# A change to a kernel

A Trainium2 kernel in raw Bass. Each change is traced through the code before it is run; then its result is given, and at the end why.

## The inputs

From the reference program:

~~~python
kernel_name = 'mk_gps_d1_gnn_r8_4ab911'
~~~

The reference program's inputs, by name, type and shape:

~~~text
x: float32 [1250, 1024]
src: int32 [20000]
dst: int32 [20000]
L0_gnn_W: float32 [1024, 1024]
L0_gnn_a: float32 [1, 2048]
L0_mix_proj_mat: float32 [64, 128]
L0_mix_wq: float32 [1024, 1024]
L0_mix_bq: float32 [1024]
L0_mix_wk: float32 [1024, 1024]
L0_mix_bk: float32 [1024]
L0_mix_wv: float32 [1024, 1024]
L0_mix_bv: float32 [1024]
L0_mix_wo: float32 [1024, 1024]
L0_mix_bo: float32 [1024]
L0_mix_ln1_g: float32 [1024]
L0_mix_ln1_b: float32 [1024]
L0_mix_w1: float32 [1024, 512]
L0_mix_b1: float32 [512]
L0_mix_w2: float32 [512, 1024]
L0_mix_b2: float32 [1024]
L0_mix_ln2_g: float32 [1024]
L0_mix_ln2_b: float32 [1024]
L0_ffn_w_gate: float32 [512, 1024]
L0_ffn_w_up: float32 [512, 1024]
L0_ffn_w_down: float32 [1024, 512]
~~~

## The kernel

This version passes the check below. Parts that the changes do not touch are left out, as marked.

~~~python
from contextlib import ExitStack
import concourse.bass as bass
import numpy as np
from concourse import mybir
ALU = mybir.AluOpType
ACT = mybir.ActivationFunctionType
AX = mybir.AxisListType
F32 = mybir.dt.float32
F32R = mybir.dt.float32r
BF16 = mybir.dt.bfloat16
FP16 = mybir.dt.float16
I32 = mybir.dt.int32
U16 = mybir.dt.uint16
N, D = 1250, 1024
E = 20000
T = 125
# ... lines 17 to 22 stand in the diff
HOT = 3
FF = 512
HEADS, DH, KMAP = 16, 64, 128
PAIRS = HEADS // 2
LN_EPS = 1e-5
GNN_EPS = 1e-5
SLOPE = 0.1
FLT_MAX = 3.4028234e38
# ... lines 31 to 34 left out
H_EXT = D + 2
H_COLS = H_EXT // 3
def f32(ap):
    return ap.bitcast(F32)
SIZES = {F32: 4, F32R: 4, I32: 4, BF16: 2, FP16: 2, U16: 2}
class Place:
    def __init__(self, nc, base, size):
        self.nc, self.at, self.end = nc, base, base + size
    def put(self, name, shape, dt):
        tensor = self.nc.alloc_sbuf_tensor_at(name, shape, dt, offset=self.at)
        self.at += (int(np.prod(shape[1:])) * SIZES[dt] + 31) // 32 * 32
        assert self.at <= self.end, name
        return tensor
class Core:
    def __init__(self, nc, stack, inputs, out):
        self.nc, self.stack, self.inp, self.out = nc, stack, inputs, out
        self.sems = []
        self.waits_passed = nc.alloc_semaphore(name="waits_passed")
        self.x_in = self.keep("x_in", [T, 2, D], F32)
        self.x_loaded = [nc.alloc_semaphore(name=f"x_loaded{i}") for i in range(2)]
        self.x_base = 0
        self.x_tiles = inputs["x"].rearrange("(i p) n -> i p n", p=T)
    def move(self, queue, out, rows_in, sem):
        queue.dma_start(out[0:T16], rows_in[0:T16]).then_inc(sem, 16)
        queue.dma_start(out[T16:T], rows_in[T16:T]).then_inc(sem, 16)
    def load_x(self, sp, i, slot):
        self.move(sp, self.x_in[:, slot, :], self.x_tiles[bass.ds(i, 1)].rearrange("a p n -> p (a n)"), self.x_loaded[slot])
    def wait_x(self, engine, i, slot):
        engine.wait_ge(self.x_loaded[slot], self.x_base + MOVED + MOVED // 2 * (i - slot))
# ... lines 64 to 77 left out
    def wo_lo(self, dve, k):
        hi, lo = self.wo_parts(k)
# ... lines 80 to 89 left out
    def sem(self, name):
        self.sems.append(self.nc.alloc_semaphore(name=name))
        return self.sems[-1]
# ... lines 93 to 96 left out
    def keep(self, name, shape, dt):
        return self.stack.enter_context(self.nc.sbuf_tensor(name, shape, dt))
def spread(vector, rows):
    return vector.rearrange("(a n) -> a n", a=1).to_broadcast([rows, vector.shape[0]])
def count_and_second_norm(core):
    nc, inp = core.nc, core.inp
    x2_hi, x2_lo = core.x2_hi, core.x2_lo
    with ExitStack() as ctx:
        over_hi, over_first_lo, over_lo, over_keys = core.late_hi(), core.early_lo(), core.late_lo(), core.keys_place()
        def ps(name, shape):
            return ctx.enter_context(nc.psum_tensor(name, shape, F32))
# ... lines 108 to 123 left out
        junk = over_lo.put("junk", [T, D], BF16)
# ... lines 125 to 158 left out
        s_z = core.sem("z4_ready")
# ... lines 160 to 234 left out
        def _(act):
# ... lines 236 to 256 left out
            def affine(i):
                if i >= 2:
                    act.wait_ge(s_lo, i - 1)
                for k in range(K8):
# ... lines 261 to 264 left out
                    last = act.activation(x2[:, i % 2, k, :], p_t[:, k // 4, (k % 4) * T:(k % 4 + 1) * T], ACT.Identity,
                                          scale=g, bias=b)
# ... lines 267 to 288 left out
        def _(dve):
# ... lines 290 to 326 left out
            def keep_lo(i):
                dve.wait_ge(s_hi, i + 1)
                cols = slice(i * T, (i + 1) * T)
                dve.tensor_tensor(x2_lo[:, :, cols], x2[:, i % 2], f32(x2_hi[:, :, cols]), ALU.subtract).then_inc(s_lo, 1)
            with dve.register("chunks_done") as done, dve.register("first_chunk") as r0, dve.register("past_chunk") as r1:
                dve.reg_mov(done, 0)
                def tile_onehots(t):
                    first, past = groups_of(dve, t, (r0, r1))
                    with dve.Fori(first, past, HOT) as g:
                        before = dve.snap(done, min_val=0, max_val=NT * (CHUNKS + HOT))
                        for j in range(HOT):
                            dve.wait_ge(s_used, before + j + 1)
                            at = bass.ds(g + j, 1)
# ... lines 340 to 358 left out
        def _(pe):
            ident = core.ident
# ... lines 361 to 379 left out
            def transposes(i):
                pe.wait_ge(s_z, i + 1)
# ... lines 382 to 390 left out
            with pe.register("chunks_done") as done, pe.register("first_chunk") as r0, pe.register("past_chunk") as r1:
                pe.reg_mov(done, 0)
                def count_tile(t):
# ... lines 394 to 397 left out
                    first, past = groups_of(pe, t, (r0, r1))
# ... lines 399 to 406 left out
                    for n, (a, w) in enumerate(THIRDS):
# ... lines 408 to 411 left out
                pe.transpose(p_cols[:, 0:COLUMN_COUNT], core.vectors[:], ident[0:COLUMN_COUNT, 0:COLUMN_COUNT]).then_inc(s_vt, 1)
# ... lines 413 to 416 left out
def attend_over_edges(core):
    nc, inp = core.nc, core.inp
# ... lines 419 to 440 stand in the diff
        s_z = core.sem("scores_ready")
        s_y = core.sem("leaky_ready")
        s_e = core.sem("edge_exp_ready")
        s_a = core.sem("edge_weights_ready")
        s_ahi = core.sem("a_hi_ready")
        s_alo = core.sem("a_lo_ready")
        s_o = core.sem("attended_in_psum")
# ... lines 448 to 450 left out
        s_hp = core.sem("above_zero_ready")
        s_elu = core.sem("elu_ready")
# ... lines 453 to 462 stand in the diff
        def _(sp):
            def load_counts(i):
                core.move(sp, counts[:, i % SLOTS], core.counts_dram[i], s_cnt[i % SLOTS])
# ... lines 466 to 472 stand in the diff
                core.load_wo(sp, k)
            sp.wait_ge(core.attention_stored, 16 * PAIRS)
            for p in range(2):
                core.load_attention(sp, p, p)
            for i in range(NT):
                if i + SLOTS < NT:
                    sp.wait_ge(s_a, parts_of(i))
                    load_counts(i + SLOTS)
                if i < NT - 1:
                    store(i)
# ... lines 483 to 493 stand in the diff
            def add_x(i):
                pool.wait_ge(s_elu, i + 1)
                pool.wait_ge(s_xb, i + 1)
                if i >= 2:
                    pool.wait_ge(s_st[i % 2], MOVED * (i // 2))
                pool.tensor_tensor(gnn[:, i % 2, :], high[:].rearrange("p a n -> p (a n)")[:, 0:D], x_in[:, i % 2, :],
                                   ALU.add).then_inc(s_gnn, 1)
            weights_lo(1)
            pool.wait_ge(s_b2, MOVED)
# ... lines 503 to 506 left out
                add_x(i)
            add_b2(NT - 1)
# ... lines 509 to 547 stand in the diff
            core.wo_hi(act, 0)
            elu_parts(NT - 2)
        @block.vector
        def _(dve):
# ... lines 552 to 577 stand in the diff
                dve.tensor_scalar(rsum[:, 0:1], p_o[0:T, i % 2, 2, D - 2 * H_COLS:D - 2 * H_COLS + 1], GNN_EPS, None,
                                  ALU.add).then_inc(s_rs, 1)
                dve.wait_ge(s_rs, 2 * i + 1)
                dve.reciprocal(rsum[:, 1:2], rsum[:, 0:1]).then_inc(s_rs, 1)
                dve.wait_ge(s_rs, 2 * i + 2)
                dve.tensor_scalar(low[:], p_o[0:T, i % 2, :, 0:H_COLS], rsum[:, 1:2], 0.0, ALU.mult, ALU.min).then_inc(s_m, 1)
            def elu_sum(i):
# ... lines 585 to 599 stand in the diff
            core.attention_lo(dve, 0)
            core.wo_lo(dve, 0)
            elu_parts(NT - 2)
# ... lines 603 to 632 stand in the diff
COLUMNS = ["L0_mix_ln1_g", "L0_mix_ln1_b", "L0_mix_bk", "L0_mix_bv", "L0_mix_bq", "L0_mix_ln2_g", "L0_mix_ln2_b",
           "L0_mix_b1"]
COLUMN_AT = {name: slice(n * K8, n * K8 + (FF // 128 if name == "L0_mix_b1" else K8)) for n, name in enumerate(COLUMNS)}
COLUMN_COUNT = COLUMN_AT["L0_mix_b1"].stop
STEPS = 5
CHUNK = 2 * T
V_GROUPS = [(0, 3), (3, 3), (6, 4)]
def linear_attention_and_node_features(core):
    nc, inp = core.nc, core.inp
    x2_hi, x2_lo = core.x2_hi, core.x2_lo
    with ExitStack() as ctx:
        early_lo, late_hi, late_lo, keys = core.early_lo(), core.late_hi(), core.late_lo(), core.keys_place()
        w_in, w_hi, w_lo = core.mix_in, core.mix_hi, core.mix_lo
        h_hi, h_lo, gnn_w_hi, gnn_w_lo = core.h_hi, core.h_lo, core.w_hi, core.w_lo
# ... lines 647 to 657 left out
        whole = late_hi.put("whole_turns", [128, 2, 512], F32)
        part = late_hi.put("part_turn", [128, 2, 512], F32)
        away = whole
        cs = late_hi.put("cos_sin", [128, 2, 1024], F32)
        cs_hi = late_hi.put("cos_sin_hi", [128, 2, 1024], F32R)
        cs_lo = late_hi.put("cos_sin_lo", [128, 2, 1024], F32R)
        kv_t = late_lo.put("kv_t", [128, 4, 128], F32)
# ... lines 665 to 671 stand in the diff
        p_tr = banks[:, 3].rearrange("p (b t) -> p b t", b=4)
        PIECES = 12
        TERNARY_AT = {5: range(0, 3), 6: range(3, 6), 7: range(6, 9), 8: range(9, 12)}
        TURNS_AT = ((0, 1), (0, 6), (1, 3))
        LAST_PAIR = PAIRS - 1
        x_in = core.x_in
        over_values, over_keys, over_in, over_x2 = core.values_place(), core.keys_place(), core.in_place(), core.x2_rest()
# ... lines 679 to 697 stand in the diff
            return k if k < len(w_raw) else k - len(w_raw)
        def lows_done(engine, k):
            engine.wait_ge(s_gwlo, k + 1)
# ... lines 701 to 729 left out
        s_a = core.sem("a_loaded")
# ... lines 731 to 742 left out
        s_sc = core.sem("weight_scale_step")
        s_tern = core.sem("ternary_step")
# ... lines 745 to 751 stand in the diff
            rows = D * 128 // weight.shape[1]
            return weight[part * rows:(part + 1) * rows, :].rearrange("(a p) n -> p a n", p=128)
        def in_slot(n):
            return f_in[:, n % 2, :].rearrange("p (a n) -> p a n", a=1 if n % PIECES < 8 else 2)
        block = ctx.enter_context(nc.Block())
        def done(j, k):
            return 2 * STEPS * j + k + 1
        def slot_free(engine, sem, j, k):
            if isinstance(j, int) and j == 0 and k < 2:
                return
            engine.wait_ge(sem, 2 * STEPS * j + k - 1)
# ... lines 763 to 779 left out
        def _(sp):
# ... lines 781 to 783 left out
            for p in range(2):
                sp.wait_ge(core.counts_stored[p], MOVED * NT // 2)
                core.load_x(sp, p, p)
            def store(j):
                sp.wait_ge(s_atk, STEPS * j + STEPS)
                sp.dma_start(core.attn_dram[bass.ds(j * 128, 128), :], attn_t[:]).then_inc(s_st, 16)
# ... lines 790 to 794 left out
            def store_piece(n):
                sp.wait_ge(s_wk, n + 1)
                which, part = divmod(n, 4)
                sp.dma_start(core.ternary_dram[which][:, part * D:(part + 1) * D], turned[:, n % 2, :]).then_inc(s_tst[n % 2], 16)
            def load_w(k):
                sp.dma_start(w_raw[raw_slot(k)], inp["L0_gnn_W"][k * 128:(k + 1) * 128, :]).then_inc(s_gw[raw_slot(k)], 16)
            for k in range(3):
                sp.wait_ge(s_wlo[k], PAIRS)
# ... lines 803 to 813 left out
            core.move(sp, a_lr, inp["L0_gnn_a"].to_broadcast([T, 2 * D]), s_a)
            sp.wait_ge(s_xt, 3)
            core.load_x(sp, 4, 0)
            store(LAST_PAIR)
            for i in range(4, NT + 3):
# ... lines 819 to 828 stand in the diff
            pool.memset(half_pi[:], HALF_PI).then_inc(s_zero, 1)
            def split_lo(which, j):
                pool.wait_ge(s_whi[which], j + 1)
                pool.tensor_tensor(w_lo[which][:], w_in[which][:], f32(w_hi[which][:]), ALU.subtract).then_inc(s_wlo[which], 1)
            def keep_lo(j, k):
                pool.wait_ge(s_cshi, done(j, k))
                pool.tensor_tensor(full(cs_lo, k), full(cs, k), f32(full(cs_hi, k)), ALU.subtract).then_inc(s_cslo[0], 1)
            pool.wait_ge(s_proj, 32)
            pool.tensor_scalar(proj[:], proj[:], 1.0 / (DH ** 0.5 * 2 * 3.141592653589793), None, ALU.mult).then_inc(s_prep, 1)
# ... lines 838 to 840 left out
            pool.tensor_tensor(proj_lo[:], proj[:], f32(proj_hi[:]), ALU.subtract).then_inc(s_prep, 1)
            pool.wait_ge(s_prep, 3)
            for n, half in enumerate((proj_lo, proj_hi)):
                pool.tensor_tensor(proj_both[:, n], f32(half[:, 0]), f32(half[:, 1]), ALU.add).then_inc(s_prep, 1)
            def load_piece(n):
                pool.dma_start(in_slot(n), piece(n % PIECES)).then_inc(s_f[n % 2], 16)
# ... lines 847 to 866 left out
            pool.wait_ge(s_at, STEPS * PAIRS)
            pool.memset(f32(h_hi[:, :, D:D + 1]), 1.0).then_inc(s_ones, 1)
            pool.memset(f32(h_hi[:, :, D + 1:]), 0.0).then_inc(s_ones, 1)
            lows_done(pool, 7)
            pool.memset(f32(h_lo[:, :, D:]), 0.0).then_inc(s_ones, 1)
            pool.tensor_copy(core.ident_b[:], core.ident[:]).then_inc(s_ib, 1)
# ... lines 873 to 883 left out
        def _(act):
# ... lines 885 to 950 left out
            def keep_turned(n):
                act.wait_ge(s_wt, n + 1)
                if n >= 2:
                    act.wait_ge(s_tst[n % 2], 16 * (n // 2))
                act.activation(turned[:, n % 2, :].rearrange("p (b t) -> p b t", b=8), p_wt[:], ACT.Copy).then_inc(s_wk, 1)
            def keep_xt_hi(i):
                act.wait_ge(s_xt, i + 1)
                if i >= 2:
                    act.wait_ge(s_h, i - 1)
                act.activation(xt_hi[i % 2][:].rearrange("p (a k) t -> p a (k t)", a=2), p_xt(i)[:, :, 0:4 * T],
                               ACT.Copy).then_inc(s_thi, 1)
# ... lines 962 to 1067 left out
            keep_xt_hi(3)
# ... lines 1069 to 1071 left out
            magnitudes(6, 7)
            keep_xt_hi(4)
            normalise(5)
# ... lines 1075 to 1088 stand in the diff
                a, w = THIRDS[n]
                dve.wait_ge(s_kqhi, 6 * j + (3 if which == QUERY else 0) + n + 1)
                if which == QUERY:
                    for h in range(2):
                        head, other = slice(h * DH, (h + 1) * DH), slice((1 - h) * DH, (2 - h) * DH)
                        last = dve.scalar_tensor_tensor(q_both[other, h, a:a + w], p_w[head, n, 0:w], bias[which][head, bass.ds(j, 1)],
                                                        f32(q_both[head, h, a:a + w]), ALU.add, ALU.subtract)
                    last.then_inc(s_qlo, 1)
                else:
                    dve.scalar_tensor_tensor(k_lo[:, a:a + w], p_w[:, n, 0:w], bias[which][:, bass.ds(j, 1)], f32(k_hi[:, a:a + w]),
                                             ALU.add, ALU.subtract).then_inc(s_klo, 1)
            def keep_v(j, group):
                first, count = V_GROUPS[group]
                dve.wait_ge(s_trhi, 4 * j + group + 1)
                dve.tensor_tensor(v_both[:, first:first + count, :, 1], p_tr[0:T, 0:count, :].rearrange("p i (h d) -> p i h d", h=2),
                                  f32(v_both[:, first:first + count, :, 0]), ALU.subtract).then_inc(s_trlo, 1)
            def add_kv(j):
                dve.wait_ge(s_kvs, 2 * j + 1)
                dve.scalar_tensor_tensor(kv_sum[:], p_tr[:, :, 0:DH], 1.0 / KMAP, kv_sum[:], ALU.mult, ALU.add).then_inc(s_kvs, 1)
# ... lines 1108 to 1113 left out
            def add_attention(j, c):
                dve.wait_ge(s_atc, STEPS * j + c + 1)
                for h in range(2):
                    head, other = slice(h * DH, (h + 1) * DH), slice((1 - h) * DH, (2 - h) * DH)
                    here = attn_t[head, c * CHUNK:(c + 1) * CHUNK]
                    last = dve.tensor_tensor(here, here, p_at(c)[other, h * CHUNK:(h + 1) * CHUNK], ALU.add)
                last.then_inc(s_atk, 1)
            def phases(j, k):
                dve.wait_ge(s_p, done(j, k))
                slot_free(dve, s_cs, j, k)
                dve.tensor_scalar(flat(whole, k), flat(p_p, k), MAGIC, -MAGIC, ALU.add, ALU.add).then_inc(s_whole, 1)
                dve.wait_ge(s_whole, done(j, k))
                dve.tensor_tensor(flat(part, k), flat(p_p, k), flat(whole, k), ALU.subtract).then_inc(s_part, 1)
            def keep_lo(j, k):
                dve.wait_ge(s_cshi, done(j, k))
                dve.tensor_tensor(full(cs_lo, k), full(cs, k), f32(full(cs_hi, k)), ALU.subtract).then_inc(s_cslo[1], 1)
            def low_of_w(k):
                dve.wait_ge(s_gwhi, k + 1)
                dve.tensor_tensor(gnn_w_lo[:, k, :], w_raw[raw_slot(k)], f32(gnn_w_hi[:, k, :]), ALU.subtract).then_inc(s_gwlo, 1)
# ... lines 1133 to 1161 left out
            def ternary_piece(n):
                which = n // 4
                scale = w_scale[:, which:which + 1]
# ... lines 1165 to 1234 left out
            dve.wait_ge(s_a, MOVED)
            keep_h(0)
            add_attention(j, 2)
            keep_lo(j, 9)
            keep_xt_lo(2)
            add_attention(j, 3)
# ... lines 1241 to 1247 stand in the diff
                if i == 5:
                    dve.wait_ge(s_tot, 1)
                    dve.tensor_reduce(w_scale[:], p_tot[:, 0:PIECES].rearrange("p (w q) -> p w q", w=3), AX.X, ALU.add).then_inc(s_sc, 1)
                    dve.wait_ge(s_sc, 1)
                    dve.tensor_scalar(core.w_mean[:], w_scale[:], 1.0 / (FF * D), 1e-5, ALU.mult, ALU.max).then_inc(s_sc, 1)
                    dve.wait_ge(s_sc, 2)
                    dve.reciprocal(w_scale[:], core.w_mean[:]).then_inc(s_sc, 1)
# ... lines 1255 to 1260 stand in the diff
                a, w = THIRDS[n]
                if first == 0:
                    pe.wait_ge(s_wlo[which], j + 1)
                for k in range(first, past):
                    for m, (left, right) in enumerate(((w_lo, x2_hi), (w_hi, x2_lo), (w_hi, x2_hi))):
                        last = pe.matmul(p_w[:, n, 0:w], left[which][:, k, :], right[:, k, a:a + w],
                                         start=(k == 0 and m == 0), stop=(k == K8 - 1 and m == 2))
                if past == K8:
                    last.then_inc(s_prod, 1)
            def value_run(j, n, first=0, past=K8):
# ... lines 1271 to 1313 left out
            def accumulate_kv(j, k):
# ... lines 1315 to 1319 left out
                hi, lo = keys_view(cs_hi, k % 2), keys_view(cs_lo, k % 2)
# ... lines 1321 to 1382 left out
            def products(i):
                pe.wait_ge(s_tlo, i + 1)
                pe.wait_ge(s_hdone, i - 1)
                at = dict(zip(TURNS_AT, TERNARY_AT.get(i - 1, ())))
# ... lines 1387 to 1394 left out
            def turn(n):
# ... lines 1396 to 1399 left out
                for b in range(8):
                    at = b if n < 8 else b % 2 * 4 + b // 2
# ... lines 1402 to 1478 left out
            transposes(3)
            first_products(2, range(half, K8))
# ... lines 1481 to 1486 stand in the diff
    W1_PARTS = K8 // 2
    F4 = FF // 128
    g2, b2c = core.cols[:, COLUMN_AT["L0_mix_ln2_g"]], core.cols[:, COLUMN_AT["L0_mix_ln2_b"]]
    b1c = core.cols[:, COLUMN_AT["L0_mix_b1"]]
    with ExitStack() as ctx:
        def sb(name, shape, dt=F32):
            return ctx.enter_context(nc.sbuf_tensor(name, shape, dt))
        raw, at_in = core.raw, core.at_in
        w_rest = sb("wo_rest", [128, 2, K8 - 1, D], F32R)
        core.wo_parts = lambda k: (core.wo_first[:, 0], core.wo_first[:, 1]) if k == 0 else (w_rest[:, 0, k - 1], w_rest[:, 1, k - 1])
# ... lines 1497 to 1501 left out
        junk = sb("junk6", [T, D], BF16)
        small = sb("small6", [T, 4])
        rsum = sb("last_row_sum", [T, 2])
        p_o = [core.psum[:, 0:2], core.psum[:, 6:8]]
# ... lines 1506 to 1509 left out
        low = x1[:, 8:10].rearrange("p a n -> p (a n)")[:, 0:3 * H_COLS].rearrange("p (a n) -> p a n", a=3)
        high = x1[:, 6:8].rearrange("p a n -> p (a n)")[:, 0:3 * H_COLS].rearrange("p (a n) -> p a n", a=3)
        gnn = x1[:, 5]
# ... lines 1513 to 1521 left out
        s_alo = core.at_lo_ready
# ... lines 1523 to 1528 left out
        s_z = core.sem("first_z7_ready")
        s_xn = core.sem("xn6_ready")
        s_xb = core.sem("xn_plus_bo_ready")
        s_o = core.sem("wo_product_done")
# ... lines 1533 to 1557 left out
        def _(act):
# ... lines 1559 to 1570 left out
            def stats(i):
# ... lines 1572 to 1575 left out
                act.activation(junk[:], x1[:, i, :], ACT.Square, bias=core.negmean[:, col],
                               accum_out=core.var[:, col]).then_inc(s_stat, 1)
# ... lines 1578 to 1616 left out
        def _(dve):
            def add(i):
# ... lines 1619 to 1624 left out
                dve.scalar_tensor_tensor(x1[:, i, :].rearrange("p (b n) -> p b n", b=2), p_o[i % 2][0:T], 1.0,
                                         xn[:, i % 2].rearrange("p (b n) -> p b n", b=2), ALU.mult, ALU.add,
                                         accum_out=core.mean[:, i:i + 1]).then_inc(s_x1, 1)
# ... lines 1628 to 1706 left out
        def sb(name, shape, dt=F32):
            return ctx.enter_context(nc.sbuf_tensor(name, shape, dt))
        def ps(name, shape, dt=F32):
# ... lines 1710 to 1731 left out
        junk = sb("junk7", [T, D], BF16)
# ... lines 1733 to 1749 left out
        s_z = core.sem("z7_ready")
# ... lines 1751 to 2192 left out
def gps_layer_kernel(nc, inputs, out):
    with ExitStack() as stack:
        core = Core(nc, stack, inputs, out)
        core.ident = core.keep("ident", [128, 128], F32)
        core.ident_ready = core.sem("ident_ready")
        core.mean = core.keep("row_sums", [T, NT], F32)
        core.negmean = core.keep("neg_means", [T, NT], F32)
        core.var = core.keep("variances", [T, NT], F32)
        core.root = core.keep("roots", [T, NT], F32)
        core.tmp = core.keep("first_rstd", [T, NT], F32)
        core.rstd = core.keep("rstd", [T, NT], F32)
        core.rstd2 = core.keep("rstd2", [T, NT], F32)
        core.ln_scale = core.keep("ln_scale", [T, NT], F32)
        core.ln_shift = core.keep("ln_shift", [T, NT], F32)
        core.xn_shift = core.keep("xn_shift", [T, NT], F32)
        core.gnn_dram = nc.dram_tensor("gnn_dram", (NT, T, D), F32).ap()
        core.counts_dram = nc.dram_tensor("counts_dram", (NT, T, NT, T), U16).ap()
        core.attn_dram = nc.dram_tensor("attn_dram", (D, N), F32).ap()
        core.ternary_dram = [nc.dram_tensor(f"ternary_dram{n}", (128, FF * D // 128), BF16).ap() for n in range(3)]
        core.ident_b = core.keep("ident_b", [128, 128], BF16)
        core.minus_half = core.keep("minus_half", [T, NT], F32)
        core.c1 = core.keep("hidden_bias", [128, FF // 128], F32)
        core.w_mean = core.keep("w_mean", [128, 3], F32)
        core.w_scale = core.keep("w_scale", [128, 3], F32)
        core.mag = core.keep("magnitude_sums", [128, 12], F32)
        core.al = core.keep("al", [T, NT], F32)
        core.ar = core.keep("ar", [T, NT], F32)
        core.vectors = core.keep("vectors", [COLUMN_COUNT, 128], F32)
        core.vectors_loaded = core.sem("vectors_loaded")
# ... lines 2222 to 2227 stand in the diff
        core.wo_hi_ready, core.wo_lo_ready, core.at_hi_ready, core.at_lo_ready, core.last_attended, core.first_transposed = (
            nc.alloc_semaphore(name=name) for name in ("wo_hi_ready", "wo_lo_ready", "at_hi_ready", "at_lo_ready",
                                                       "last_tile_attended", "first_z7_transposed"))
        core.mix_loaded, core.mix_hi_ready, core.mix_lo_ready = (
            [nc.alloc_semaphore(name=f"{what}_{n}") for n in "vkq"] for what in ("weights_loaded", "weights_hi", "weights_lo"))
        with ExitStack() as gnn:
            core.attn_t = gnn.enter_context(nc.sbuf_tensor("attn_t", [128, N], F32, side="right"))
            core.h_hi = gnn.enter_context(nc.sbuf_tensor("h_hi", [T, NT, H_EXT], F32R, side="right"))
            hi_at = nc.sbuf_top
            core.h_lo = gnn.enter_context(nc.sbuf_tensor("h_lo", [T, NT, H_EXT], F32R, side="right"))
            lo_at = nc.sbuf_top
            h_bytes, two_tiles, half_mix, keys_bytes = 4 * NT * H_EXT // 32 * 32, 8224, 2 * 4 * D, 2 * 5024
            x2_at = (nc.sbuf_base + 31) // 32 * 32
            with nc.sbuf_tensor("x2", [128, 2 * K8 * N], F32R) as x2:
# ... lines 2242 to 2247 stand in the diff
                    core.in_place = lambda: Place(nc, mixes_at + 2 * half_mix + keys_bytes, half_mix)
                    core.early_hi = lambda: Place(nc, hi_at, two_tiles)
                    core.late_hi = lambda: Place(nc, hi_at + two_tiles, h_bytes - two_tiles)
# ... lines 2251 to 2256 stand in the diff
                    lo_v, lo_k, hi_v, hi_k = (values.put(f"mix_{name}", shape, F32R) for name in ("lo_v", "lo_k", "hi_v", "hi_k"))
                    hi_q, lo_q = (first_h.put(f"mix_{name}", shape, F32R) for name in ("hi_q", "lo_q"))
# ... lines 2259 to 2268 stand in the diff
            core.wo_first = prefetch.enter_context(nc.sbuf_tensor("wo_first", [128, 2, D], F32R))
            core.at_hi = [prefetch.enter_context(nc.sbuf_tensor("at_hi0", [128, K8, T], F32R))]
# ... lines 2271 to 2277 stand in the diff
        core.w1_lo = stack.enter_context(nc.sbuf_tensor("w1_lo", [128, K8, FF], F32R, side="right"))
        project_attention(core)
        core.renew_semaphores()
# ... lines 2281 to 2301 left out
~~~

## The check

Each version is built for the chip and then run in the instruction-level simulator with its race detector on. The run must end, and the outputs must be finite and agree with the reference within bounds. A version can fail by a data race, a semaphore race, a deadlock, NaN or inf, wrong values, a read of memory that it has not written, or a refusal by the build. The simulator fills memory that was never written with NaN and refuses most reads of bytes that still belong to an earlier tile.

## Change 1, to the kernel above

~~~diff
--- before.py
+++ after.py
@@ -17,6 +17,8 @@
 NT = N // T
 T16 = T // 16 * 16
 MOVED = 32
+HALF_D = NT // 2
+HALF = HALF_D * T
 K8 = D // 128
 CHUNKS = E // T
 EDGE_ROWS = CHUNKS // 2
@@ -419,22 +421,35 @@
     h_hi, h_lo = core.h_hi, core.h_lo
     SLOTS = 3
     with ExitStack() as ctx:
-        def sb(name, shape, dt=F32):
-            return ctx.enter_context(nc.sbuf_tensor(name, shape, dt))
+        place = Place(nc, core.attend_at, core.junk_at - core.attend_at)
         al_all = core.attn_t[0:T]
-        counts = sb("counts", [T, SLOTS, NT, T], U16)
-        z = sb("z", [T, 2, NT, T])
-        a_hi = sb("a_hi", [T, 2, NT, T], F32R)
-        a_lo = sb("a_lo", [T, 2, NT, T], F32R)
+        counts = core.counts
+        odd = [place.put(name, [T, NT, T], dt) for name, dt in (("z1", F32), ("a_hi1", F32R), ("a_lo1", F32R))]
         x_in = core.x_in
-        low = sb("low", [T, 3, H_COLS])
-        high = sb("high", [T, 3, H_COLS])
-        gnn = sb("gnn", [T, 2, D])
-        rsum = sb("rsum", [T, 2])
-        b2 = sb("b2", [T, D])
-        warm = sb("exp_table_warm", [T, 1])
+        low = place.put("low", [T, 3, H_COLS], F32)
+        high = place.put("high", [T, 3, H_COLS], F32)
+        gnn = core.keys_place().put("gnn", [T, 2, D], F32)
+        rsum = place.put("rsum", [T, 2], F32)
+        b2 = place.put("b2", [T, D], F32)
         p_o = core.psum[:, 0:6].rearrange("p (a b) n -> p a b n", a=2)
-        p_al0 = core.psum[:, 6, 0:T]
+        last_h = core.last_h_of(core.psum)
+        AL_AT = [None] + [(6 + (i - 1) // 4, (i - 1) % 4) if i < NT - 1 else (3, 0) for i in range(1, NT)]
+        def kept_in(kind, i, first, past):
+            if i % 2:
+                return odd[kind][:, first:past].rearrange("p d s -> p (d s)")
+            whole = core.first_weights[kind][:, :, 0:HALF]
+            return whole[:, first // HALF_D] if first else whole
+        def like(i, first, ap):
+            if i % 2 or first:
+                return ap.rearrange("p d s -> p (d s)")
+            return ap.rearrange("p (h d) s -> p h (d s)", h=2)
+        def stationary(kind, i, d):
+            if i % 2:
+                return odd[kind][:, d, :]
+            return core.first_weights[kind][:, d // HALF_D, d % HALF_D * T:(d % HALF_D + 1) * T]
+        s_hhi9 = core.sem("last_h_hi_kept")
+        s_dots9 = core.sem("last_dot_products_done")
+        s_h9 = core.sem("last_h_lo_kept")
         s_al = core.sem("al_spread_in_psum")
         s_alk = core.sem("al_spread_kept")
         s_cnt = [core.sem(f"counts_loaded{i}") for i in range(SLOTS)]
@@ -453,10 +468,11 @@
         s_gnn = core.sem("gnn_tile_ready")
         s_b2 = core.sem("b2_loaded")
         s_xb = core.sem("x_plus_b2_ready")
-        s_warm = core.sem("exp_table_loaded")
-        PARTS = [(0, 0, 5), (0, 5, NT)] + [(i, 0, NT) for i in range(1, NT)]
+        PARTS = [(0, HALF_D, NT)] + [(i, 0, NT) for i in range(1, NT)]
         def parts_of(i):
-            return i + 2
+            return i + 1
+        def wait_counts(engine, i):
+            engine.wait_ge(s_cnt[i % SLOTS], MOVED * (i // SLOTS + (1 if i % SLOTS else 0)))
         s_st = core.gnn_stored
         block = ctx.enter_context(nc.Block())
         @block.sync
@@ -466,7 +482,7 @@
             def store(i):
                 sp.wait_ge(s_gnn, i + 1)
                 core.move(sp, core.gnn_dram[i], gnn[:, i % 2, :], s_st[i % 2])
-            for i in range(SLOTS):
+            for i in range(1, SLOTS):
                 load_counts(i)
             core.move(sp, b2, spread(inp["L0_mix_b2"], T), s_b2)
             for k in range(RAW):
@@ -483,11 +499,13 @@
                     core.load_x(sp, (i + 2) % NT, i % 2)
             for p in range(2):
                 sp.wait_ge(s_st[p], MOVED * ((NT - p) // 2))
+                sp.wait_ge(core.ternary_stored[p], 16 * 6)
         @block.gpsimd
         def _(pool):
             def weights_lo(i):
                 pool.wait_ge(s_ahi, parts_of(i))
-                pool.tensor_tensor(a_lo[:, i % 2], z[:, i % 2], f32(a_hi[:, i % 2]), ALU.subtract).then_inc(s_alo, 1)
+                z, hi, lo = (kept_in(kind, i, 0, NT) for kind in range(3))
+                pool.tensor_tensor(lo, z, f32(hi), ALU.subtract).then_inc(s_alo, 1)
             def add_b2(i):
                 core.wait_x(pool, i, i % 2)
                 pool.tensor_tensor(x_in[:, i % 2, :], x_in[:, i % 2, :], b2[:], ALU.add).then_inc(s_xb, 1)
@@ -509,39 +527,34 @@
             pool.wait_ge(s_xb, NT)
         @block.scalar
         def _(act):
-            act.activation(warm[:], core.ident[0:T, 0:1], ACT.Exp).then_inc(s_warm, 1)
-            act.wait_ge(core.attention_stored, 16 * PAIRS)
-            act.wait_ge(s_al, 1)
-            act.activation(al_all[:, 0:T], p_al0[0:T], ACT.Copy).then_inc(s_alk, 1)
+            act.activation(h_hi[:, NT - 1:NT, 0:D], last_h, ACT.Copy).then_inc(s_hhi9, 1)
             def spread_kept():
-                act.wait_ge(s_al, 2)
-                for b in range(3):
-                    first, past = max(1, 4 * b), min(4 * b + 4, NT)
-                    last = act.activation(al_all[:, first * T:past * T], p_o[0:T, 1, b, (first - 4 * b) * T:(past - 4 * b) * T], ACT.Copy)
+                act.wait_ge(s_al, 1)
+                for bank, first, past in ((6, 1, 5), (7, 5, 9), (3, 9, 10)):
+                    last = act.activation(al_all[:, first * T:past * T], core.psum[0:T, bank, 0:(past - first) * T], ACT.Copy)
                 last.then_inc(s_alk, 1)
             def exps(n):
                 i, first, past = PARTS[n]
                 act.wait_ge(s_y, n + 1)
-                act.activation(z[:, i % 2, first:past], z[:, i % 2, first:past], ACT.Exp, scale=-1.0).then_inc(s_e, 1)
+                z = kept_in(0, i, first, past)
+                act.activation(z, z, ACT.Exp, scale=-1.0).then_inc(s_e, 1)
             def weights_hi(n):
                 i, first, past = PARTS[n]
                 act.wait_ge(s_a, n + 1)
                 if i >= 2:
                     act.wait_ge(s_o, i - 1)
-                act.activation(a_hi[:, i % 2, first:past], z[:, i % 2, first:past], ACT.Copy).then_inc(s_ahi, 1)
+                act.activation(kept_in(1, i, first, past), kept_in(0, i, first, past), ACT.Copy).then_inc(s_ahi, 1)
             def elu_parts(i):
                 act.wait_ge(s_m, i + 1)
                 act.wait_ge(s_gnn, i)
                 act.activation(high[:], p_o[0:T, i % 2, :, 0:H_COLS], ACT.Relu, scale=rsum[:, 1:2]).then_inc(s_hp, 1)
                 act.activation(low[:], low[:], ACT.Exp).then_inc(s_em, 1)
             exps(0)
-            exps(1)
             weights_hi(0)
-            weights_hi(1)
             spread_kept()
             for i in range(1, NT):
-                exps(i + 1)
-                weights_hi(i + 1)
+                exps(i)
+                weights_hi(i)
                 if i >= 2:
                     elu_parts(i - 2)
             core.attention_hi(act, 0)
@@ -552,26 +565,46 @@
             def scores(n):
                 i, first, past = PARTS[n]
                 w = past - first
-                dve.wait_ge(s_alk, 1 if i == 0 else 2)
+                if i == 0:
+                    dve.wait_ge(s_dots9, 2)
+                else:
+                    dve.wait_ge(s_alk, 1)
                 if i >= 2:
                     dve.wait_ge(s_alo, parts_of(i - 2))
-                here = z[:, i % 2, first:past]
-                dve.tensor_tensor(here, al_all[:, i * T:(i + 1) * T].rearrange("p (a s) -> p a s", a=1).to_broadcast([T, w, T]),
-                                  core.ar[:, first:past].rearrange("p (d a) -> p d a", a=1).to_broadcast([T, w, T]),
-                                  ALU.add).then_inc(s_z, 1)
+                here = kept_in(0, i, first, past)
+                al = al_all[:, i * T:(i + 1) * T]
+                if i % 2 or first:
+                    dve.tensor_tensor(here.rearrange("p (d s) -> p d s", d=w), al.rearrange("p (a s) -> p a s", a=1).to_broadcast([T, w, T]),
+                                      core.ar[:, first:past].rearrange("p (d a) -> p d a", a=1).to_broadcast([T, w, T]),
+                                      ALU.add).then_inc(s_z, 1)
+                else:
+                    shape = [T, 2, HALF_D, T]
+                    dve.tensor_tensor(here.rearrange("p h (d s) -> p h d s", d=HALF_D),
+                                      al.rearrange("p (a b s) -> p a b s", a=1, b=1).to_broadcast(shape),
+                                      core.ar[:, 0:NT].rearrange("p (h d a) -> p h d a", h=2, a=1).to_broadcast(shape),
+                                      ALU.add).then_inc(s_z, 1)
                 dve.wait_ge(s_z, n + 1)
                 dve.scalar_tensor_tensor(here, here, SLOPE, here, ALU.mult, ALU.max).then_inc(s_y, 1)
             def weights(n):
                 i, first, past = PARTS[n]
-                here = z[:, i % 2, first:past]
+                here = kept_in(0, i, first, past)
                 dve.wait_ge(s_e, n + 1)
-                dve.wait_ge(s_cnt[i % SLOTS], MOVED * (i // SLOTS + 1))
-                dve.scalar_tensor_tensor(here, here, FLT_MAX, counts[:, i % SLOTS, first:past], ALU.min, ALU.mult).then_inc(s_a, 1)
+                wait_counts(dve, i)
+                dve.scalar_tensor_tensor(here, here, FLT_MAX, like(i, first, counts[:, i % SLOTS, first:past]), ALU.min, ALU.mult
+                                         ).then_inc(s_a, 1)
             def first_weights_lo(n):
-                i, first, past = PARTS[n]
+                z, hi, lo = (kept_in(kind, *PARTS[n]) for kind in range(3))
                 dve.wait_ge(s_ahi, n + 1)
-                dve.tensor_tensor(a_lo[:, i, first:past], z[:, i, first:past], f32(a_hi[:, i, first:past]),
-                                  ALU.subtract).then_inc(s_alo, 1)
+                dve.tensor_tensor(lo, z, f32(hi), ALU.subtract).then_inc(s_alo, 1)
+            def last_dots():
+                for n, dot in enumerate((core.al, core.ar)):
+                    dve.wait_ge(s_dots9, n)
+                    dve.scalar_tensor_tensor(core.dot_junk[:], last_h, 1.0, core.a_lr[:, n * D:(n + 1) * D].rearrange("p (b n) -> p b n", b=2),
+                                             ALU.mult, ALU.mult, accum_out=dot[:, NT - 1:NT]).then_inc(s_dots9, 1)
+            def last_h_lo():
+                dve.wait_ge(s_hhi9, 1)
+                dve.tensor_tensor(h_lo[:, NT - 1:NT, 0:D].rearrange("p a (b n) -> p (a b) n", b=2), last_h,
+                                  f32(h_hi[:, NT - 1:NT, 0:D]).rearrange("p a (b n) -> p (a b) n", b=2), ALU.subtract).then_inc(s_h9, 1)
             def elu_parts(i):
                 dve.wait_ge(s_o, i + 1)
                 dve.wait_ge(s_hp, i)
@@ -585,15 +618,14 @@
                 dve.wait_ge(s_em, i + 1)
                 dve.wait_ge(s_hp, i + 1)
                 dve.scalar_tensor_tensor(high[:], low[:], -1.0, high[:], ALU.add, ALU.add).then_inc(s_elu, 1)
+            last_dots()
             scores(0)
-            scores(1)
+            last_h_lo()
             weights(0)
-            weights(1)
             first_weights_lo(0)
-            first_weights_lo(1)
             for i in range(1, NT):
-                scores(i + 1)
-                weights(i + 1)
+                scores(i)
+                weights(i)
                 if i >= 2:
                     elu_parts(i - 2)
                     elu_sum(i - 2)
@@ -603,30 +635,36 @@
             elu_sum(NT - 2)
         @block.tensor
         def _(pe):
-            for i in range(NT):
-                to = p_al0[0:T] if i == 0 else p_o[0:T, 1, i // 4, (i % 4) * T:(i % 4 + 1) * T]
-                last = pe.matmul(to, core.al[:, i:i + 1].to_broadcast([T, T]),
-                                 core.ident[0:T, 0:T], start=True, stop=True)
-                if i == 0:
-                    last.then_inc(s_al, 1)
-            last.then_inc(s_al, 1)
+            def third(i, n, ds):
+                cols = slice(n * H_COLS, (n + 1) * H_COLS)
+                for d in ds:
+                    for m, (left, right) in enumerate(((2, h_hi), (1, h_lo), (1, h_hi))):
+                        last = pe.matmul(p_o[0:T, i % 2, n, 0:H_COLS], stationary(left, i, d), right[:, d, cols],
+                                         start=(d == 0 and m == 0), stop=(d == NT - 1 and m == 2))
+                return last
             def products(part):
                 i, first, past = PARTS[part]
                 pe.wait_ge(s_alo, part + 1)
+                if i == 0:
+                    pe.wait_ge(s_h9, 1)
                 if i >= 2:
                     pe.wait_ge(s_em, i - 1)
                     pe.wait_ge(s_hp, i - 1)
                 for n in range(3):
-                    cols = slice(n * H_COLS, (n + 1) * H_COLS)
-                    for d in range(first, past):
-                        for m, (left, right) in enumerate(((a_lo, h_hi), (a_hi, h_lo), (a_hi, h_hi))):
-                            last = pe.matmul(p_o[0:T, i % 2, n, 0:H_COLS], left[:, i % 2, d, :], right[:, d, cols],
-                                             start=(d == 0 and m == 0), stop=(d == NT - 1 and m == 2))
-                if past == NT:
-                    last.then_inc(s_o if i < NT - 1 else core.last_attended, 1)
+                    last = third(i, n, range(first, past))
+                last.then_inc(s_o if i < NT - 1 else core.last_attended, 1)
+            third(0, 0, range(HALF_D))
+            third(0, 1, range(HALF_D))
+            pe.wait_ge(s_dots9, 2)
+            for i in range(1, NT):
+                bank, at = AL_AT[i]
+                last = pe.matmul(core.psum[0:T, bank, at * T:(at + 1) * T], core.al[:, i:i + 1].to_broadcast([T, T]),
+                                 core.ident[0:T, 0:T], start=True, stop=True)
+            last.then_inc(s_al, 1)
+            third(0, 2, range(HALF_D))
             for part in range(len(PARTS)):
-                if part == 2:
-                    pe.wait_ge(s_alk, 2)
+                if part == 1:
+                    pe.wait_ge(s_alk, 1)
                 products(part)
 VALUE, KEY, QUERY = 0, 1, 2
 MIX_WEIGHTS = ["L0_mix_wv", "L0_mix_wk", "L0_mix_wq"]
@@ -665,7 +703,7 @@
         kv_sum = late_lo.put("kv_sum", [128, 4, DH], F32)
         kv_both = late_lo.put("kv_both", [128, 4, 2, DH], F32R)
         attn_t = core.attn_t
-        banks = ctx.enter_context(nc.psum_tensor("pairs_and_h", [128, 8, 512], F32))
+        banks = core.psum
         p_w, p_p, p_kv = banks[:, 0:3], banks[:, 4:6], banks[:, 6:8]
         def p_at(c):
             return p_kv[:, (c + 1) % 2]
@@ -679,19 +717,21 @@
         xt = [[over_values.put(f"xt_{half}{i}", [128, K8, T], F32R) for half in ("hi", "lo")] for i in range(2)]
         xt_hi, xt_lo = [[pair[half] for pair in xt] for half in range(2)]
         w_raw = [w_in[n][:].rearrange("p k n -> p (k n)") for n in range(3)] + [over_keys.put(f"w_raw{n}", [128, D], F32)[:] for n in (3, 4)]
-        a_lr = core.keys_place().put("a_lr", [T, 2 * D], F32)
+        a_lr = core.a_lr
         f_in = over_in.put("f_in", [128, 2, D], F32)
         ternary = over_x2.put("ternary_out", [128, 3, D], BF16)
         turned = over_x2.put("ternary_turned", [128, 2, D], BF16)
         below = over_x2.put("below", [128, D], BF16)
-        junk = over_x2.put("dot_junk", [T, 2, 512], BF16)
+        junk = core.dot_junk
         ones = core.attn_t[:, 0:128]
         mag = core.mag
         w_scale = core.w_scale
         p_tot = banks[:, 6]
         p_wt = banks[:, 7].bitcast(BF16).rearrange("p (b t) -> p b t", b=8)
+        zf, af_hi, af_lo = (tensor[:, 0, 0:HALF] for tensor in core.first_weights)
+        p_al0 = banks[0:T, 6, 0:T]
         def p_h(i):
-            return banks[0:T, 2 * (i % 2):2 * (i % 2) + 2]
+            return core.last_h_of(banks) if i == NT - 1 else banks[0:T, 2 * (i % 2):2 * (i % 2) + 2]
         def p_xt(i):
             return banks[:, 2:4] if i < 2 else banks[:, 4:6]
         def raw_slot(k):
@@ -745,7 +785,11 @@
         s_ib = core.sem("ident_b_ready")
         s_wt = core.sem("ternary_transposed")
         s_wk = core.sem("ternary_transposed_kept")
-        s_tst = [core.sem(f"ternary_stored{i}") for i in range(2)]
+        s_tst = core.ternary_stored
+        s_al0 = core.sem("al_of_tile_0_in_psum")
+        s_al0k = core.sem("al_of_tile_0_kept")
+        s_first = core.sem("first_weights_step")
+        s_cnt0 = core.sem("counts_of_tile_0_loaded")
         def piece(n):
             which, part = divmod(n, 4)
             weight = inp[("L0_ffn_w_gate", "L0_ffn_w_up", "L0_ffn_w_down")[which]]
@@ -819,10 +863,11 @@
                 if 4 < i < NT + 2:
                     sp.wait_ge(s_xt, i - 1)
                     core.load_x(sp, i % NT, i % 2)
+                if i == NT + 2:
+                    sp.wait_ge(s_tern, 2 * PIECES)
+                    core.move(sp, core.counts[:, 0], core.counts_dram[0], s_cnt0)
                 for n in TERNARY_AT.get(i - 4, ()):
                     store_piece(n)
-            for p in range(2):
-                sp.wait_ge(s_tst[p], 16 * PIECES // 2)
         @block.gpsimd
         def _(pool):
             pool.memset(proj[:], 0.0).then_inc(s_zero, 1)
@@ -1075,14 +1120,22 @@
             magnitudes(8, 9)
             keep_h_hi(3)
             magnitudes(10, 11)
-            for i in range(5, NT + 1):
-                if i < NT:
-                    keep_xt_hi(i)
+            for i in range(5, NT):
+                keep_xt_hi(i)
                 if i + 1 < NT:
                     normalise(i + 1)
                 for n in TERNARY_AT.get(i - 2, ()):
                     keep_turned(n)
                 keep_h_hi(i - 1)
+            act.wait_ge(s_al0, 1)
+            act.activation(core.attn_t[0:T, 0:T], p_al0, ACT.Copy).then_inc(s_al0k, 1)
+            keep_turned(PIECES - 3)
+            keep_turned(PIECES - 2)
+            act.wait_ge(s_first, 2)
+            act.activation(zf, zf, ACT.Exp, scale=-1.0).then_inc(s_first, 1)
+            act.wait_ge(s_first, 4)
+            act.activation(af_hi, zf, ACT.Copy).then_inc(s_first, 1)
+            keep_turned(PIECES - 1)
         @block.vector
         def _(dve):
             def keep_run(which, j, n):
@@ -1241,7 +1294,7 @@
             keep_h(1)
             add_attention(j, 4)
             keep_xt_lo(3)
-            for i in range(3, NT + 1):
+            for i in range(3, NT):
                 keep_h(i - 1)
                 if i + 1 < NT:
                     keep_xt_lo(i + 1)
@@ -1255,6 +1308,19 @@
                     dve.wait_ge(s_sc, 3)
                 for n in TERNARY_AT.get(i, ()):
                     ternary_piece(n)
+            dve.wait_ge(s_al0k, 1)
+            dve.tensor_tensor(zf.rearrange("p (d s) -> p d s", d=HALF_D),
+                              core.attn_t[0:T, 0:T].rearrange("p (a s) -> p a s", a=1).to_broadcast([T, HALF_D, T]),
+                              core.ar[:, 0:HALF_D].rearrange("p (d a) -> p d a", a=1).to_broadcast([T, HALF_D, T]),
+                              ALU.add).then_inc(s_first, 1)
+            dve.wait_ge(s_first, 1)
+            dve.scalar_tensor_tensor(zf, zf, SLOPE, zf, ALU.mult, ALU.max).then_inc(s_first, 1)
+            dve.wait_ge(s_first, 3)
+            dve.wait_ge(s_cnt0, MOVED)
+            dve.scalar_tensor_tensor(zf, zf, FLT_MAX, core.counts[:, 0, 0:HALF_D].rearrange("p d s -> p (d s)"), ALU.min,
+                                     ALU.mult).then_inc(s_first, 1)
+            dve.wait_ge(s_first, 5)
+            dve.tensor_tensor(af_lo, zf, f32(af_hi), ALU.subtract).then_inc(s_first, 1)
         @block.tensor
         def _(pe):
             def product(which, j, n, first=0, past=K8):
@@ -1481,6 +1547,9 @@
             for i in range(3, NT):
                 if i + 1 < NT:
                     transposes(i + 1)
+                else:
+                    pe.wait_ge(s_sc, 1)
+                    pe.matmul(p_al0, core.al[:, 0:1].to_broadcast([T, T]), core.ident[0:T, 0:T], start=True, stop=True).then_inc(s_al0, 1)
                 products(i)
 def project_attention(core):
     nc, inp, x1 = core.nc, core.inp, core.rows
@@ -2222,6 +2291,7 @@
         core.cols = core.keep("columns", [128, COLUMN_COUNT], F32)
         core.counts_stored = [nc.alloc_semaphore(name=f"counts_stored{i}") for i in range(2)]
         core.gnn_stored = [nc.alloc_semaphore(name=f"gnn_stored{i}") for i in range(2)]
+        core.ternary_stored = [nc.alloc_semaphore(name=f"ternary_stored{i}") for i in range(2)]
         core.attention_stored = nc.alloc_semaphore(name="attention_stored")
         core.attention_loaded = [nc.alloc_semaphore(name=f"attention_loaded{i}") for i in range(2)]
         core.raw_loaded = [nc.alloc_semaphore(name=f"raw_loaded{i}") for i in range(RAW)]
@@ -2242,6 +2312,7 @@
                 core.x2_hi, core.x2_lo = (x2[:, n * K8 * N:(n + 1) * K8 * N].rearrange("p (k n) -> p k n", k=K8) for n in range(2))
                 core.w_hi, core.w_lo = (x2[:, n * K8 * D:(n + 1) * K8 * D].rearrange("p (k n) -> p k n", k=K8) for n in range(2))
                 mixes_at = (nc.sbuf_base + 31) // 32 * 32
+                mixes_end = mixes_at + 3 * half_mix + keys_bytes
                 with nc.sbuf_tensor("mixes_and_keys", [128, (2 * half_mix + keys_bytes + half_mix) // 4], F32):
                     core.values_place = lambda: Place(nc, mixes_at, 2 * half_mix)
                     core.keys_place = lambda: Place(nc, mixes_at + 2 * half_mix, keys_bytes)
@@ -2251,6 +2322,13 @@
                     core.early_lo = lambda: Place(nc, lo_at, two_tiles)
                     core.late_lo = lambda: Place(nc, lo_at + two_tiles, h_bytes - two_tiles - 4 * D)
                     core.x2_rest = lambda: Place(nc, x2_at + 8 * K8 * D, 8 * K8 * (N - D))
+                    core.a_lr = core.keys_place().put("a_lr", [T, 2 * D], F32)
+                    core.first_weights = [nc.alloc_sbuf_tensor_at(name, [T, 2, 2 * K8 * T], dt, offset=mixes_at + 2528 * n)
+                                          for n, (name, dt) in enumerate((("z0", F32), ("a_hi0", F32R), ("a_lo0", F32R)))]
+                    core.counts = core.in_place().put("counts", [T, 3, NT, T], U16)
+                    core.junk_at = x2_at + 8 * K8 * D + 3 * 4 * D
+                    core.dot_junk = Place(nc, core.junk_at, 2 * D).put("dot_junk", [T, 2, 512], BF16)
+                    core.last_h_of = lambda banks: banks[0:T, 4:6]
                     values, ins, first_h = core.values_place(), core.in_place(), core.early_hi()
                     last_in = Place(nc, lo_at + h_bytes - 4 * D, 4 * D)
                     shape = [128, K8, 128]
@@ -2259,10 +2337,10 @@
                     core.mix_in = [ins.put("mix_in_v", shape, F32), ins.put("mix_in_k", shape, F32), last_in.put("mix_in_q", shape, F32)]
                     core.mix_hi, core.mix_lo = [hi_v, hi_k, hi_q], [lo_v, lo_k, lo_q]
                     count_and_second_norm(core)
+                    core.psum = stack.enter_context(nc.psum_tensor("rows_in_psum", [128, 8, 512], F32))
                     linear_attention_and_node_features(core)
                 core.renew_semaphores()
                 core.next_reading()
-            core.psum = stack.enter_context(nc.psum_tensor("rows_in_psum", [128, 8, 512], F32))
             prefetch = gnn.enter_context(ExitStack())
             core.raw = prefetch.enter_context(nc.sbuf_tensor("raw_weights", [128, RAW, D], F32))
             core.at_in = prefetch.enter_context(nc.sbuf_tensor("at_in", [128, 2, K8, T], F32))
@@ -2271,7 +2349,9 @@
             core.at_lo = [prefetch.enter_context(nc.sbuf_tensor("at_lo0", [128, K8, T], F32R))]
             core.wo_parts = lambda k: (core.wo_first[:, 0], core.wo_first[:, 1])
             prefetch = stack.enter_context(prefetch.pop_all())
-            attend_over_edges(core)
+            core.attend_at = (nc.sbuf_base + 31) // 32 * 32
+            with nc.sbuf_tensor("attending", [128, (mixes_end - nc.sbuf_base - 32) // 4], F32):
+                attend_over_edges(core)
             core.next_reading()
         core.rows = core.stack.enter_context(nc.sbuf_tensor("rows", [T, NT, D], F32, side="right"))
         core.w1_hi = stack.enter_context(nc.sbuf_tensor("w1_hi", [128, K8, FF], F32R, side="right"))
~~~

### Trace

**Step 1, the hunks in order.**
- Constants: HALF_D=5, HALF=625.
- `attend_over_edges` storage: odd tiles go in a `Place` from `attend_at` to `junk_at`, even tiles in `core.first_weights`. `gnn` moves over the keys, `counts` over `in_place`. New semaphores are s_hhi9, s_dots9, s_h9. `PARTS` has 10 entries, the first being (0,5,10), and `parts_of`=i+1.
- sp: `counts` slot 0 is no longer first loaded here, and the ternary-store waits move to the end of this block.
- Pool, Activation, Vector: new views, and the `attention_stored` wait and warm-up Exp are gone. Tile 9 of h is kept here.
- PE: `third`, with al spreads in banks 6, 7 and 3.
- Linear block: `banks` is `core.psum`, h tile 9 goes to banks 4-5, and the first half of tile 0's weights is computed here. `counts` slot 0 is loaded after s_tern 24.
- Kernel body: `a_lr`, `first_weights`, `counts`, `dot_junk` and `psum` are placed early, and `attending` reserves space.

**Step 2, bytes of first_weights.** Offsets are 2528n and each half is 8000 B apart. Half 0 spans 0-2500, 2528-5028 and 5056-7556; half 1 is the same plus 8000, ending at 15556, below 16384. The xt buffers are 4000 B each, so half 0 lies over xt[0] and half 1 over xt[1]. Does `zf` overwrite xt[0] while it is read? Its last reader is products(8). PE issues the al0 matmul after products(8), and matmuls complete in order. Activation waits s_al0, and Vector waits s_al0k before writing. products(9) uses xt[1]. Half 1 is written only in the next block. No overlap in time remains.

**Step 3, h tile 9 in banks 4-5.** `p_xt(9)` is also banks 4-5. products(9) has `pe.wait_ge(s_tlo, i + 1)`, 10, and the low split follows the high copy, so both reads are over. In the attend block products(1) writes banks 3-5. Before it, PE passes s_h9≥1 in products(0) and `pe.wait_ge(s_alk, 1)`. The dots precede the low split on Vector, so every reader is covered.

**Step 4, al0 and bank 6.** `p_tot` is bank 6. PE waits s_sc≥1, raised by the reduce that reads `p_tot`. That reduce comes after keep_h(4) on Vector, so al[:,0] and ar[:,0:5] are also written. `ones` is attn_t[:,0:128]; its matmul reader precedes s_tot, so Activation's copy into attn_t[0:T,0:T] is late enough.

**Step 5, the removed `attention_stored` wait.** It guarded the DMA store of attn_t. The passing linear block already writes `ones` into that same tensor after the last pair and feeds it to `p_tot` at i=5. The writer's lines are left out; a wait for the last store must stand there for the passing version to be race-free. With the block end between, `spread_kept` inherits it. This rests partly on unseen lines.

**Step 6, cycle in the linear tail?** Activation: i=7,8,9 keep pieces 0-8; then the s_al0 copy, keep_turned(9), (10), s_first≥2, Exp, s_first≥4, copy, keep_turned(11). PE's turn(11) needs at most piece 10 kept. sp at i=11 stores 6, 7, 8; at i=12 it waits s_tern 24, loads counts, and stores 9, 10, 11. keep_turned(9) needs s_tst[1]≥64 (pieces 1,3,5,7), (10) needs s_tst[0]≥80 (0,2,4,6,8), and (11) needs s_tst[1]≥80, piece 9. Piece 9's store follows s_wk 10. s_first goes 1, 2 (Vector), 3 (Activation), 4 (Vector, after s_cnt0 32), 5, 6. Every wait has an earlier producer. The increments inside `ternary_piece` are left out; 24 fits two per piece.

**Step 7, counts.** 3·10·125·2 = 7500 B fits 8192. Slot 0 lies over f_in and is loaded after s_tern 24. In attend, `wait_counts` gives tile 0 → 0, tile 1 → 32, tile 3 → 32, tile 9 → 96 on slot 0, whose loads are 3, 6 and 9: 96. Slot 1 at tile 7 → 96, from loads 1, 4, 7. These agree, and Vector already passed s_cnt0 for tile 0.

**Step 8, attend chain.** dots → s_dots9 2 → scores(0), s_y 1 → exps(0) → weights(0), s_a 1 → weights_hi(0), s_ahi 1 → first_weights_lo(0), s_alo 1 → products(0). Tile 5: scores waits s_alo 4 (tile 3 split), weights_hi waits s_o 4 (products(3)). Tile 9: s_o 8, present. scores(1) needs s_alk from `spread_kept`, which needs s_al, which needs only s_dots9. Pool's s_alo increment for tile 1 follows Vector's through s_a 2. No deadlock appears. Accumulation: third(0,n,0-4) starts with d=0,m=0 and products(0) continues with d=5..9. The al matmuls use other banks, so their clears spare banks 0-2.

**Step 9, place and in-flight DMAs.** Place contents: 3·5024 + 4128 + 4128 + 32 + 4096 = 27456 B. Prefetch takes 24192 + 4096·RAW. `turned` is at x2_at+71680 to +75776 and its stores may still run, as their wait is at the block end. With RAW=4 the place ends at +68032, clear. With RAW=5 it would end at +72128 and b2's tail would meet `turned`. RAW is left out, so this stays open. `below`, `dot_junk` (77824 to 79872) and the 80000 B of x2 agree. `gnn` over `a_lr`: Pool's first write follows s_elu, long after s_dots9 2.

**Step 10, operands.** The 4-D score views have partition plus three free dimensions, like `keep_v` already. `act.activation(h_hi[:, NT - 1:NT, 0:D], last_h, ...)` pairs [T,1,1024] with [T,2,512]: equal counts, different shape. Vector's twin rearranges explicitly. Whether the builder demands equal shapes is not shown by a printed line; the hardware patterns are separate per operand.

**Step 11, two readers of banks 4-5.** At the attend start Activation copies `last_h` with no wait, and Vector's `dve.wait_ge(s_dots9, 0)` passes at once, reading the same banks. The Trainium skill's PSUM page says that reads against reads of one bank and quadrant also collide on hardware. No line orders them. The data are only read, so a detector of conflicting memory accesses sees no write; a bank-level detector would report it. `keep_h` and `keep_h_hi`, left out, would show whether the passing block does likewise.

**Step 12, weighing.** Counts, lifetimes and accumulation hold. The open points are the read-read pair of step 11 (first in time if checked), RAW in step 9, and the shape in step 10. The riskiest new write, `zf` over xt[0], is closed by `dve.wait_ge(s_al0k, 1)`. A pass is forecast, with a data race as the leading alternative.

Verdict before the run: it passes the check (chance of passing: 66 in 100).

### Result

The version failed with a data race.

~~~text
PsumBankConflict: PSUM bank conflict (core 0): DVE READ(rows_in_psum) and the earlier Activation READ(rows_in_psum) both use PSUM bank 4, partitions 0-31, and nothing orders them: the earlier instruction is Activation instruction #793 and engine DVE is only synchronized with Activation instructions through #792.
Prior Instruction I-5055 : ACT Activation out=[dt.float32r@h_hi_set+9234:[[10260, 125], [1, 1024]]] in=[dt.float32@rows_in_psum_set+2048:[[4096, 125], [1, 1024]], 0, 1, 0] func=ActivationFunctionType.Copy  update:S[last_h_hi_kept]++1
Current Instruction I-5151 : DVE TensorScalarPtr wait:S[last_dot_products_done]>=0 out=[dt.bfloat16@dot_junk_54_set:[[1024, 125], [1, 1024]], dt.float32@al_set+9:[[10, 125], [1, 1]]] in=[dt.float32@rows_in_psum_set+2048:[[4096, 125], [1, 1024]], 1, dt.float32@a_lr_49_set:[[2048, 125], [1, 1024]]] op0=AluOpType.mult reverse0=False op1=AluOpType.mult reverse1=False apply_transpose=False is_tensor_scalar_addr=False is_scalar_tensor_tensor=True is_tensor_tensor_scan=False negate_second_output=False  update:S[last_dot_products_done]++1
~~~

## Trying a fix

Step 11 found this. I-5055 (Activation #793) is the `h_hi` copy of `last_h`; I-5151 is the first dot, whose `last_dot_products_done` wait for 0 passes at once. Vector is synchronized only through #792. The dots must wait for `s_hhi9`; `last_h_lo` already does.

~~~diff
--- before.py
+++ after.py
@@ -598,4 +598,5 @@
                 dve.tensor_tensor(lo, z, f32(hi), ALU.subtract).then_inc(s_alo, 1)
             def last_dots():
+                dve.wait_ge(s_hhi9, 1)
                 for n, dot in enumerate((core.al, core.ar)):
                     dve.wait_ge(s_dots9, n)
~~~

Vector now first reads banks 4 and 5 after Activation's copy has completed. That copy waits for nothing inside the block, so the new wait closes no cycle, and PE's first write to these banks still follows `s_h9`. No semaphore count or byte total changes. The remaining risk is a fault hidden so far: `b2` meeting `turned` if RAW is 5, or an ordering that rests on lines left out. Chance of passing: 80 in 100.

The patched version failed with a data race.

~~~text
RaceCondition: Single-core race (core 0)
WRITE(b2_4888) without proper synchronization with prior op READ(ternary_turned_1828) that updates ternary_stored0 to 96, but this WRITE only waited on ternary_stored0 >= 80. Both are SDMA packets (numbered per (queue, engine) ring, over the whole run, in the order their producers registered them): prior is packets on HWDGE queue of SP (qSPDynamicHW) engines 0,1,2,3,4,5,6,7,8,9,10,11,12,13,14,15 (#130 on engine 0); current is packets on HWDGE queue of SP (qSPDynamicHW) engines 0,1,2,3,4,5,6,7,8,9,10,11,12,13,14,15 (#136 on engine 0): the two DMAs spray these bytes over their engines differentl [cut]
[cut]
~~~

### A second try, on top of the first

The bank conflict is gone; a fault it hid now shows, one that step 9 left open. The load of `b2` writes bytes that the store of piece 10 may still read: `turned` slot 0, whose sixth store raises `ternary_stored0` to 16·6 = 96. Only 80 was waited for, through `keep_turned(10)`. With RAW at least 5, the place ends at +72128 or beyond, past `turned`'s start at +71680, so `b2` meets it. The change moved both store waits behind all of sp's work. A repair must put them before the first write over `turned`. Queue order is no substitute, because different engines carry the bytes. Placed ahead of `load_counts(1)`, the waits also cover, through `s_cnt[1]` and `weights(1)`, later writes of `high` and `rsum`, should RAW be larger. The waits at the end then become redundant and stay.

~~~diff
--- before.py
+++ after.py
@@ -483,4 +483,6 @@
                 sp.wait_ge(s_gnn, i + 1)
                 core.move(sp, core.gnn_dram[i], gnn[:, i % 2, :], s_st[i % 2])
+            for p in range(2):
+                sp.wait_ge(core.ternary_stored[p], 16 * 6)
             for i in range(1, SLOTS):
                 load_counts(i)
~~~

Twelve pieces give six stores per slot, so both semaphores reach 96 from stores issued in the previous block, and nothing in this block feeds them: no cycle. After the waits every read of `turned` has ended, so `b2` may land. No address changes. What remains is a third fault later in the run, in lifetimes of `gnn`, `counts` or the other moved tiles that rest on lines left out. Chance of passing: 78 in 100.

The patched version passed the check.

The run confirms both repairs together; the patched version was not run on a chip. The patch cures both races but orders more than needed. If RAW is 5, slot 1 of `turned` starts at +73728, beyond `b2`'s end, so only the wait for slot 0 is required, just before `b2`'s load. The loads of `counts` slots 1 and 2 now wait for the last ternary stores too, though they write none of those bytes. RAW 5, and the cover for a larger one, are guesses at a left-out line.

## Why change 1 failed

The deciding rule is in the Trainium skill's PSUM page: two engines may not use one bank and 32-partition quadrant at once, reads against reads included. Before the change, tile 9 of h was kept inside the linear block, where left-out lines of `keep_h` and `keep_h_hi` likely ordered the two readers.

A chip would be harmed if the reads overlap, which is likely as both open the block (not run). The same page reports Activation and Vector reads colliding with an error and mostly wrong data.

The second rule: a DMA may overwrite the source of an earlier DMA only once that one's read has ended. Ring order gives this within one queue of one engine and nothing across engines. Before the change, `sp.wait_ge(s_tst[p], 16 * PIECES // 2)` closed the linear block, ahead of any load of `b2`.

The trace in hindsight. Step 11 reached the exact pair, quoted the empty wait, cited the rule that reads collide and said that a bank-level detector would report it. It left open which kind of detector the check has; the message, a `PsumBankConflict`, shows that it is that kind. With no other wait on the copy before the dots, step 12 should have forecast a data race instead of a pass. Looking to the omitted `keep_h` was unnecessary.

Step 3 said "every reader is covered"; it covered the readers only against the later write by PE, not against each other.

Step 9 had the second race in hand: with RAW=5, "b2's tail would meet `turned`". The first try's run bears out the overlap, though it prints no RAW. A wait moved behind the load whose bytes it guards was reason enough to lower the chance further. Step 12's "Counts, lifetimes and accumulation hold" was false for the lifetime of `turned` slot 0.

Step 10's shape question is settled by the message: both operands print as `[1, 1024]` per partition, and the kernel was built. The semaphore counts of steps 6 and 7 held in the patched version, which passed.

To carry over. When a change lets two engines use the same PSUM bank and 32-partition quadrant, even only to read and even at different columns, order the two accesses by a semaphore that the second engine waits for before its first access; a wait for 0 orders nothing, and the absence of a write is no defence in one bank and quadrant. When a change moves a wait for a DMA later, check every write that now comes before it against the bytes that the DMA still reads.
